# A change to a kernel

A Trainium2 kernel in raw Bass. Each change is traced through the code before it is run; then its result is given, and at the end why.

## The inputs

From the reference program:

~~~python
kernel_name = 'mk_macaron_d1_jaxref_r8_0dc3fc'
~~~

The reference program's inputs, by name, type and shape:

~~~text
L0_attn_hidden_states: float32 [16, 256, 128]
L0_attn_Wq: float32 [128, 128]
L0_attn_Wk: float32 [128, 128]
L0_attn_Wv: float32 [128, 128]
L0_attn_Wo: float32 [128, 128]
L0_ffn_gate_w: float32 [8, 128]
L0_ffn_expert_bias: float32 [8]
L0_ffn_w1: float32 [8, 128, 352]
L0_ffn_w2: float32 [8, 352, 128]
L0_ffn_w3: float32 [8, 128, 352]
~~~

## The kernel

This version passes the check below. Parts that the changes do not touch are left out, as marked.

~~~python
from contextlib import ExitStack
import concourse.bass as bass
import numpy as np
from concourse import mybir
P = 128
BATCH, SEQ, D = 16, 256, 128
HEADS, HD = 16, 8
PAIRS = HEADS // 2
EXPERTS, HIDDEN, TOP_K = 8, 352, 2
TILES = BATCH * SEQ // P
HALVES = 2
TH = TILES // HALVES
NB = BATCH // HALVES
NT = TOP_K * TH + EXPERTS - 1
NP = TOP_K * TH // 2
NS = EXPERTS - 1
NL = NP + NS
HC = -(-HIDDEN // P)
HT = HIDDEN - (HC - 1) * P
WROW = 2 * HIDDEN + HC * D
WRING = 4
LN_EPS = 1e-5
FAR = 1e30
TWO_ONES = float(np.uint32(0x3F803F80).view(np.float32))
RG = TH // 4
RING = 4
XR = 16
LEAD = 5
BESIDE = 4
KT = TOP_K * TH
NTERM = 7
STACK = HD * NTERM
ROWS = 64
F32, BF16, I32 = mybir.dt.float32, mybir.dt.bfloat16, mybir.dt.int32
ALU, ACT, AX = mybir.AluOpType, mybir.ActivationFunctionType, mybir.AxisListType
C_ID, C_BEFORE, C_ONES = 0, P, 2 * P
C_REV = 3 * P
C_STEP = C_REV + EXPERTS
C_TILE = C_STEP + TH
C_SEG = C_TILE + NL
C_PART = C_SEG + EXPERTS * TH
C_TOK = C_PART + 1
C_IOTA = C_TOK + KT
C_END = C_IOTA + P
def constants():
# ... lines 46 to 53 left out
    c[:, C_SEG:C_PART] = np.tile(np.arange(TH) > 0, EXPERTS)
# ... lines 55 to 58 left out
def wait(eng, sem, value):
    if value > 0:
        eng.wait_ge(sem, value)
def aside(sides, i):
    for side, ticks, settle in sides:
        advance(side, ticks, i)
        if i == settle:
            for _ in side:
                pass
def advance(side, ticks, i):
    for _ in range(ticks(i)):
        next(side, None)
def build(nc, x, xt, wq, wk, wv, wo, gate, bias, experts, consts, out):
    with ExitStack() as ctx:
        def sb(name, shape, dt=F32):
            return ctx.enter_context(nc.sbuf_tensor(name, shape, dt))
        def sem(name):
            return ctx.enter_context(nc.semaphore(name))
        X = sb("X", [P, TILES, D])
        CT = sb("CT", [P, C_END])
        WR = sb("WR", [P, WRING, WROW])
        GATE = sb("GATE", [P, EXPERTS])
        BIAS = sb("BIAS", [P, EXPERTS])
# ... lines 82 to 84 left out
        mean, var, rstd, rough = ([sb(f"{n}{h}", [P, TH]) for h in range(HALVES)]
                                  for n in ("mean", "var", "rstd", "rough"))
        shift = [sb(f"shift{h}", [P, TH]) for h in range(HALVES)]
        amean, arstd = sb("amean", [P, TILES]), sb("arstd", [P, TILES])
        msum, mdiff, msq, rr = (sb(n, [P, TH]) for n in ("msum", "mdiff", "msq", "rr"))
# ... lines 90 to 114 left out
        rows = sb("rows", [P, TOP_K, TH, D])
# ... lines 116 to 129 left out
        ye = sb("ye", [P, RING, 2, D])
        routed_rows = [nc.dram_tensor(f"routed_rows{h}", [TOP_K * TH * P, D], F32).ap() for h in range(HALVES)]
        slots_out = [nc.dram_tensor(f"slots_out{h}", [NT * P, D], F32).ap() for h in range(HALVES)]
        WQ, WK, WV, WO = (sb(n, [P, D]) for n in ("WQ", "WK", "WV", "WO"))
# ... lines 134 to 137 left out
        QS = [sb(f"QS{q}", [P, PAIRS, SEQ], BF16) for q in range(3)]
        KS = [sb(f"KS{q}", [P, PAIRS, SEQ], BF16) for q in range(3)]
        V1 = [sb(f"V1_{q}", [P, 2, HEADS, 32]) for q in range(4)]
        PT = sb("PT", [P, 4, 2, 2, SEQ])
# ... lines 142 to 147 left out
        scratch = nc.dram_tensor("stacks", [2, 2, 2, PAIRS, HD, NTERM, SEQ], BF16).ap()
        banks = ctx.enter_context(nc.psum_tensor("banks", [P, 8, 512], F32))
        PS = [banks[:, b, :] for b in range(8)]
        MAXIMA = (PS[3], PS[4], PS[7])
# ... lines 152 to 170 left out
        s_y, s_ye = sem("s_y"), sem("s_ye")
        s_st = [sem(f"s_st{r}") for r in range(RING)]
        GC = 4
        s_gath = [[sem(f"s_gath{h}_{c}") for c in range(GC)] for h in range(HALVES)]
        s_comb = sem("s_comb")
        s_out = sem("s_out")
        s_xa, s_at, s_ate, s_qk, s_v, s_ve = (sem(n) for n in ("s_xa", "s_at", "s_ate", "s_qk", "s_v", "s_ve"))
        s_hi, s_res, s_mid, s_lo = (sem(n) for n in ("s_hi", "s_res", "s_mid", "s_lo"))
        s_wr = [sem(f"s_wr{q}") for q in range(2)]
        s_stack = [[sem(f"s_stack{q}_{c}") for c in range(2)] for q in range(3)]
        s_mrow = [sem(f"s_mrow{q}") for q in range(3)]
        s_s, s_max, s_nm, s_nmt, s_nmte = (sem(n) for n in ("s_s", "s_max", "s_nm", "s_nmt", "s_nmte"))
        s_sc, s_exp2, s_av, s_ove = (sem(n) for n in ("s_sc", "s_exp2", "s_av", "s_ove"))
        s_ot, s_on, s_ont, s_onte, s_proj, s_add = (sem(n) for n in ("s_ot", "s_on", "s_ont", "s_onte",
                                                                     "s_proj", "s_add"))
        s_wa, s_vzero = sem("s_wa"), sem("s_vzero")
        chain = [0]
        def link(eng, ins):
            chain[0] += 1
            ins.then_inc(s_dve, 1)
            eng.wait_ge(s_dve, chain[0])
        block = ctx.enter_context(nc.Block())
        def norm_stats(eng, h, tiles, mean, added=0):
            for t in range(0, TH, 4):
                wait(eng, s_add, min(added, 1) * (h * TH + t + 4) // 2)
                for i in range(t, t + 4):
                    chain[0] += 1
                    eng.bn_stats(stats6[:, i, :], tiles[:, i, :]).then_inc(s_dve, 1)
                yield
            yield from norm_sums(eng, h, slice(0, TH), mean)
        def norm_sums(eng, h, t, mean):
            eng.wait_ge(s_dve, chain[0])
            link(eng, eng.tensor_tensor(msum[:, t], stats6[:, t, 1], stats6[:, t, 4], ALU.add))
            link(eng, eng.tensor_tensor(mdiff[:, t], stats6[:, t, 1], stats6[:, t, 4], ALU.subtract))
            link(eng, eng.tensor_tensor(var[h][:, t], stats6[:, t, 2], stats6[:, t, 5], ALU.add))
            yield
            link(eng, eng.tensor_scalar(mean, msum[:, t], 0.5, None, ALU.mult))
            link(eng, eng.scalar_tensor_tensor(msq[:, t], mdiff[:, t], 0.25, mdiff[:, t], ALU.mult, ALU.mult))
            link(eng, eng.tensor_scalar(var[h][:, t], var[h][:, t], 1.0 / D, LN_EPS, ALU.mult, ALU.add))
            eng.tensor_tensor(var[h][:, t], var[h][:, t], msq[:, t], ALU.add).then_inc(s_var, 1)
            yield
        def norm_root(eng, n, h, t, rstd):
            yield
            eng.wait_ge(s_pow, n + 1)
            if n == 0:
                link(eng, eng.reciprocal(rough[h][:, t], rough[h][:, t]))
            link(eng, eng.tensor_tensor(rr[:, t], rough[h][:, t], rough[h][:, t], ALU.mult))
            link(eng, eng.scalar_tensor_tensor(rr[:, t], rr[:, t], -0.5, var[h][:, t], ALU.mult, ALU.mult))
            link(eng, eng.scalar_tensor_tensor(rstd, rr[:, t], 1.5, rough[h][:, t], ALU.add, ALU.mult))
            yield
        def finish(eng, n, h, *chunks):
            per = TH // GC
            for c in chunks:
                combine_part(eng, h, h, c)
                yield
                for i in range(c * per, (c + 1) * per):
                    eng.wait_ge(s_comb, GC * h + c + 1)
                    chain[0] += 1
                    eng.bn_stats(stats6[:, i, :], X[:, h * TH + i, :]).then_inc(s_dve, 1)
                yield
            t = tiles_of_chunks(*chunks)
            tiles = slice(h * TH + t.start, h * TH + t.stop)
            yield from norm_sums(eng, h, t, amean[:, tiles])
            yield from norm_root(eng, n, h, t, arstd[:, tiles])
        def tiles_of_chunks(*chunks):
            return slice(chunks[0] * TH // GC, (chunks[-1] + 1) * TH // GC)
        def route_norm(eng, n, h, added=0):
            yield from norm_stats(eng, h, X[:, h * TH:(h + 1) * TH, :], mean[h][:], added)
            yield from norm_root(eng, n, h, slice(0, TH), rstd[h][:])
            link(eng, eng.scalar_tensor_tensor(shift[h][:], mean[h][:], -1.0, rstd[h][:], ALU.mult, ALU.mult))
        def route_vector(eng, g, h):
            xh = X[:, h * TH:(h + 1) * TH, :]
            eng.wait_ge(s_lge, (1, 2, 2 + NB, 2 + BATCH)[g])
# ... lines 244 to 284 left out
            wait(eng, s_xr, rows_made(g))
            wait(eng, s_xv, TH * int(g == 3))
            eng.tensor_tensor(factor[:], coef[:], over_k(rstd), ALU.mult).then_inc(s_coef, 1)
            eng.tensor_tensor(offset[:], coef[:], over_k(shift), ALU.mult).then_inc(s_coef, 1)
# ... lines 289 to 377 left out
        def raw_logits(eng, h, where):
            flat = rows[:].rearrange("p k t d -> p (k t d)")
            for i in range(TH):
                c = EXPERTS * (i + 1 - h)
                if i % (TH // (HALVES - h)) == 0:
                    eng.wait_ge(s_xtr[2 * h + i // (TH // 2)], 16)
                last = eng.matmul(where[:, c:c + EXPERTS], flat[:, (h * TH + i) * P:(h * TH + i + 1) * P], GATE[:],
                                  start=True, stop=True)
            if h == 0:
                eng.wait_ge(s_const, 32)
                last = eng.matmul(where[:, 0:EXPERTS], ones, GATE[:], start=True, stop=True)
            last.then_inc(s_lg, 1)
# ... lines 390 to 431 left out
        def rows_made(g):
            return KT * g - TH * int(g == 3)
        def rows_vector(eng):
            eng.wait_ge(s_coef, 2 * 3)
            eng.wait_ge(s_comb, GC * HALVES)
            for t in range(TH):
                eng.tensor_scalar(rows[:, 1, t, :], X[:, t, :], factor[:, 1, t:t + 1], offset[:, 1, t:t + 1],
                                  ALU.mult, ALU.add).then_inc(s_xv, 1)
                if t % 4 == 3:
                    yield
        def first_rows_sync(eng):
            for i in range(3, KT, 4):
                eng.wait_ge(s_xr, i + 1)
                rows_store(eng, 0, i, xn)
        def last_rows_sync(eng):
            for k, c in ((0, 0), (0, 1), (0, 2), (1, 0), (0, 3), (1, 1), (1, 2), (1, 3)):
                if k == 0:
                    eng.wait_ge(s_xr, rows_made(2) + 4 * c + 4)
                    rows_store(eng, 0, 4 * c + 3, xn)
                else:
                    eng.wait_ge(s_xv, 4 * c + 4)
                    rows_store(eng, 0, TH + 4 * c + 3, rows[:, 1])
            weights(eng, HALVES * NL)
            for c in range(RG):
                eng.wait_ge(s_xn[c], 16 * TOP_K * 3)
            weights(eng, HALVES * NL + 1)
        def rows_store(eng, h, i, made):
            t = i % TH
            eng.dma_start(routed_rows[h].rearrange("(t p) d -> p t d", p=P)[:, i - 3:i + 1, :],
                          made[:, t - 3:t + 1, :]).then_inc(s_xn[t // 4], 16)
        def root_gpsimd(eng, n, h, t=slice(0, TH)):
            eng.wait_ge(s_var, n + 1)
            eng.tensor_tensor(rough[h][:, t], var[h][:, t], half_power[:, t], ALU.pow).then_inc(s_pow, 1)
        def load_of(i):
            g, j = i // NL, i % NL
            if j % 3 == 2:
                return g, NP + j // 3, 1, (2 * NP + j // 3) * P
            l = j - (j + 1) // 3
            return g, l, 2, 2 * l * P
        def landed(i):
            return 16 * sum(load_of(k)[2] for k in range(i % XR, i + 1, XR))
        def stored(i):
            return 16 * sum(load_of(k)[2] for k in range(i % RING, i + 1, RING))
        def gathers_in(eng, g):
            h = g % HALVES
            eng.wait_ge(s_idx, g + 1)
            for c in range(RG):
                eng.wait_ge(s_xn[c], 16 * TOP_K * (g + 1))
            for i in range(g * NL, (g + 1) * NL):
                _, l, w, row = load_of(i)
                wait(eng, s_xt, i - XR + 1)
                for a in range(w):
# ... lines 484 to 487 left out
                    yield
        def gathers_out(eng, g):
            for n in range(KT):
                gather_out(eng, g, n)
                yield
        def gather_out(eng, g, n):
            h, t, k = g % HALVES, n // TOP_K, n % TOP_K
            if n == 0:
                eng.wait_ge(s_lg, 2)
                for r in range(RING):
                    eng.wait_ge(s_st[r], stored((g + 1) * NL - 1 - (((g + 1) * NL - 1 - r) % RING)))
            if n % (KT // GC) == 0:
                wait(eng, s_comb, GC * (g - 1) + n * GC // KT + 1)
            eng.indirect_dma_start(rows[:, k, t, :], None, slots_out[h],
                                   bass.IndirectOffsetOnAxis(ap=slot[h][:, k, t:t + 1], axis=0))\
               .then_inc(s_gath[h][t * GC // TH], 16)
        def combine_part(eng, g, h, c):
            per = TH // GC
            eng.wait_ge(s_gath[h][c], 16 * TOP_K * per * (g // HALVES + 1))
            a, b = (rows[:, k, c * per:(c + 1) * per, :] for k in range(TOP_K))
            xc = X[:, h * TH + c * per:h * TH + (c + 1) * per, :]
            link(eng, eng.tensor_tensor(a, a, b, ALU.add))
            eng.scalar_tensor_tensor(xc, a, 0.5, xc, ALU.mult, ALU.add).then_inc(s_comb, 1)
        def combine(eng, g, h):
            for c in range(GC):
                combine_part(eng, g, h, c)
                yield
        def weights(eng, i):
            g, l, w, row = load_of(i)
            if l == 0:
                eng.wait_ge(s_expert, g + 1)
            e = eng.value_load(expert[g % HALVES][0:1, l:l + 1], min_val=0, max_val=EXPERTS - 1)
            wait(eng, s_y, i - WRING + 1)
            if i % (HALVES * NL) in range(2, WRING):
                eng.wait_ge(s_xt, i - 1)
            eng.dma_start(WR[:, i % WRING, :], experts[bass.ds(e, 1), :, :].squeeze(0))\
               .then_inc(s_wl[i % WRING], 16)
        def expert_sync(eng, first, last, *sides, begun=0):
            lag = 2
            def rows_out(i):
                g, l, w, row = load_of(i)
                eng.wait_ge(s_ye, i + 1)
                for a in range(w):
                    eng.dma_start(slots_out[g % HALVES][row + a * P:row + (a + 1) * P, :], ye[:, i % RING, a, :])\
                       .then_inc(s_st[i % RING], 16)
# ... lines 533 to 538 left out
        def tail_bank(i):
            return PS[7] if HALVES * NL <= i < HALVES * NL + BESIDE else PS[6]
        def expert_tensor(eng, first, last, *sides, between=()):
            def turn(i):
                g, l, w, row = load_of(i)
                eng.wait_ge(s_xe[i % XR], landed(i))
                wait(eng, s_xte, i)
                for a in range(w):
                    done = eng.transpose(PS[0][:, a * P:(a + 1) * P], xe[:, i % XR, a, :], ident)
                done.then_inc(s_xt, 1)
# ... lines 549 to 574 left out
            def down(i):
                g, l, w, row = load_of(i)
                eng.wait_ge(s_hidtail, i + 1)
                eng.wait_ge(s_hid, i + 1)
                wait(eng, s_ye, i)
                for a in range(w):
                    for c in range(HC):
# ... lines 582 to 597 left out
        def expert_scalar(eng, first, last, *sides, between=()):
            def turned(i):
                g, l, w, row = load_of(i)
                eng.wait_ge(s_xt, i + 1)
                wait(eng, s_u3, i - 1)
                eng.copy(xeT[:, i % 2, 0:w * P], PS[0][:, 0:w * P]).then_inc(s_xte, 1)
            turned(first)
            for i in range(first, last + 1):
# ... lines 606 to 612 left out
                    eng.activation(act1[0:HT, i % 2, 2 * n:3 * n], tail_bank(i)[0:HT, 0:n], ACT.Silu).then_inc(s_acttail, 1)
                if i + 1 < last:
                    turned(i + 1)
                aside(between, i)
                if i > first:
                    g, l, w, row = load_of(i - 1)
                    r = (i - 1) % RING
                    eng.wait_ge(s_y, i)
                    wait(eng, s_st[r], stored(i - 1 - RING))
                    eng.copy(ye[:, r, 0:w, :].rearrange("p a d -> p (a d)"), PS[1][:, 0:w * D]).then_inc(s_ye, 1)
                aside(sides, i)
        def expert_vector(eng, first, last, *sides):
            for i in range(first, last):
                g, l, w, row = load_of(i)
                n = w * P
                eng.wait_ge(s_acttail, i + 1)
                wait(eng, s_y, i - 1)
                eng.tensor_tensor(hidT[0:HT, i % 2, 2 * n:3 * n], tail_bank(i)[0:HT, n:2 * n],
                                  act1[0:HT, i % 2, 2 * n:3 * n],
                                  ALU.mult).then_inc(s_hidtail, 1)
                eng.wait_ge(s_u3, i + 1)
                eng.wait_ge(s_act, i + 1)
                eng.tensor_tensor(hidT[:, i % 2, 0:2 * n], PS[3 + 2 * (i % 2)][:, 0:2 * n], act1[:, i % 2, 0:2 * n],
                                  ALU.mult).then_inc(s_hid, 1)
                aside(sides, i)
        scale = float(HD) ** -0.5
        def maxima_of(n, u):
            m, pair = n + 1 + (u >= 3), (u + 5) % PAIRS
            return (m, pair) if 1 <= m < BATCH else None
        def turn_normed(eng, m, bank):
            for i in range(2):
                last = eng.transpose(bank[:, i * P:(i + 1) * P], xa[:, i, :], ident)
            last.then_inc(s_at, 1)
        def queries_keys(eng, m, bank):
            eng.wait_ge(s_ate, m + 1)
            for part, w in enumerate((WQ, WK)):
                last = eng.matmul(bank[:, part * SEQ:(part + 1) * SEQ], w[:], xaT[:], start=True, stop=True)
            last.then_inc(s_qk, 1)
        def value_rows(eng, m, bank):
            eng.wait_ge(s_res, m + 1)
            for kt in range(2):
                last = eng.matmul(bank[:, kt * P:(kt + 1) * P], xaT[:, kt * P:(kt + 1) * P], WV[:],
                                  start=True, stop=True)
            last.then_inc(s_v, 1)
        def copy_turned(eng, m, bank):
            eng.wait_ge(s_at, m + 1)
            wait(eng, s_v, m)
            eng.copy(xaT[:], bank[:, 0:SEQ]).then_inc(s_ate, 1)
        def split_high(eng, m, bank):
            eng.wait_ge(s_qk, m + 1)
            if m >= 2:
                eng.wait_ge(s_wr[m % 2], 64 * (m // 2))
            eng.copy(split[m % 2][:, :, 0, :], bank[:, :].rearrange("p (s n) -> p s n", s=2)).then_inc(s_hi, 1)
        def split_middle(eng, m):
            eng.wait_ge(s_res, m + 1)
            eng.copy(split[m % 2][:, :, 1, :], resid[:, :, :]).then_inc(s_mid, 1)
        def copy_values(eng, m, bank):
            eng.wait_ge(s_v, m + 1)
            wait(eng, s_av, PAIRS // 2 * (m - 3))
            eng.copy(V1[m % 4][:, :, :, 0:HD],
                     bank[:, 0:2 * P].rearrange("p (k a d) -> p k a d", k=2, d=HD)).then_inc(s_ve, 1)
        def split_rest(eng, m, bank):
            eng.wait_ge(s_hi, m + 1)
            wait(eng, s_lo, m)
            eng.tensor_tensor(resid[:], bank[:, :].rearrange("p (s n) -> p s n", s=2),
                              split[m % 2][:, :, 0, :], ALU.subtract).then_inc(s_res, 1)
        def split_low(eng, m):
            eng.wait_ge(s_mid, m + 1)
            eng.tensor_tensor(split[m % 2][:, :, 2, :], resid[:], split[m % 2][:, :, 1, :],
                              ALU.subtract).then_inc(s_lo, 1)
        def largest(eng, f):
            pair, e = f // 2 % PAIRS, f % 2
            eng.wait_ge(s_s, f + 1)
            eng.tensor_reduce(mx[:, :, e, pair], maxima_bank(f)[:, :].rearrange("p (q n) -> p q n", q=2),
                              AX.X, ALU.max).then_inc(s_max, 1)
        def maxima_bank(f):
            return PS[7] if f < 2 * PAIRS else MAXIMA[f % 3]
# ... lines 690 to 709 left out
        def prologue_scalar(eng):
            for m in range(2):
                copy_turned(eng, m, PS[7])
                yield
                split_high(eng, m, PS[7])
                yield
                split_middle(eng, m)
                copy_values(eng, m, PS[7])
                yield
# ... lines 719 to 731 left out
        def prologue_sync(eng):
            split_out(eng, 0)
            yield
            stack(eng, 0, 0)
            yield
            split_out(eng, 1)
            yield
            stack(eng, 0, 1)
            yield
            for c in range(2):
                stack(eng, 1, c)
                yield
        def turn_maxima(eng):
            for qt in range(2):
                last = eng.transpose(PS[6][0:4 * PAIRS, :].bitcast(BF16)[:, qt * P:(qt + 1) * P],
                                     nm[:, qt, :], identb[:])
            last.then_inc(s_nmt, 1)
        def copy_maxima(eng):
            eng.copy(nmT[:], PS[6][0:4 * PAIRS, :].bitcast(BF16)[:, 0:SEQ]).then_inc(s_nmte, 1)
        def negate_maxima(eng):
            m4 = mx[:].rearrange("p q e r -> p q (e r)")
            n4 = nm[:].rearrange("p q (t m) -> p q t m", t=2)
            link(eng, eng.tensor_scalar(n4[:, :, 0, :], m4, -1.0, None, ALU.mult))
            eng.scalar_tensor_tensor(n4[:, :, 1, :], m4, -1.0, n4[:, :, 0, :], ALU.mult,
                                     ALU.subtract).then_inc(s_nm, 1)
# ... lines 757 to 772 left out
        def opening_scalar(eng):
            eng.wait_ge(s_nmt, 1)
            copy_maxima(eng)
            copy_turned(eng, 2, PS[5])
            split_high(eng, 2, PS[5])
            split_middle(eng, 2)
            copy_values(eng, 2, PS[5])
# ... lines 780 to 842 left out
        def keep_pace(eng, products, where=PS[4]):
            for _ in range(products):
                eng.matmul(where[:, 0:D], ident, WO[:], start=True, stop=True)
        def turn_values(eng, n, qt):
            eng.wait_ge(s_ove, 2 * n)
            if qt == 0:
                eng.wait_ge(s_ve, min(n + 4, BATCH))
                eng.wait_ge(s_nmte, min(n + 2, BATCH))
                wait(eng, s_add, n - 1)
            else:
                eng.wait_ge(s_on, 2 * n - 1)
            for c in range(HEADS // 4):
                last = eng.transpose(PS[6][:, c * P:(c + 1) * P], oT[:, c, qt * P:(qt + 1) * P], ident)
            last.then_inc(s_ot, 1)
        def turn_out(eng, n):
            eng.wait_ge(s_on, 2 * n)
            for qt in range(2):
                last = eng.transpose(PS[6][:, qt * P:(qt + 1) * P], on[:, qt, :], ident)
            last.then_inc(s_ont, 1)
        def project(eng, n):
            eng.wait_ge(s_onte, n)
            for qt in range(2):
                last = eng.matmul(PS[6][:, qt * P:(qt + 1) * P], onT[:, qt * P:(qt + 1) * P], WO[:],
                                  start=True, stop=True)
            last.then_inc(s_proj, 1)
# ... lines 868 to 886 left out
        def ending_scalar(eng):
            read_values(eng, BATCH - 1, 1)
            raw_turned(eng, BATCH - 2)
            yield
            raw_read(eng, BATCH - 2)
            yield
            copy_out(eng, BATCH)
            yield
            raw_turned(eng, BATCH - 1)
            yield
            raw_read(eng, BATCH - 1)
            yield
        def ending_vector(eng):
            for qt in range(2):
                normalise(eng, BATCH, qt)
                yield
            add_out(eng, BATCH)
            yield
        def turn_raw(eng, m):
            eng.wait_ge(s_add, m + 1)
            eng.wait_ge(s_ve, min(m + 5, BATCH))
            eng.wait_ge(s_nmte, min(m + 3, BATCH))
            for i in range(2):
                last = eng.transpose(PS[6][:, SEQ + i * P:SEQ + (i + 1) * P], X[:, 2 * m + i, :], ident)
            last.then_inc(s_rt, 1)
        def gate_raw(eng, m):
            eng.wait_ge(s_rte, m + 1)
            eng.wait_ge(s_res, min(m + 6, BATCH))
            for i in range(2):
                c = SEQ + i * EXPERTS
                last = eng.matmul(PS[6][:, c:c + EXPERTS], xrT[:, i * P:(i + 1) * P], GATE[:], start=True, stop=True)
            last.then_inc(s_lg, 1)
        def largest_scores(eng, todo, e):
# ... lines 920 to 923 left out
            if pair % 4 == 0 and e == 0:
                eng.wait_ge(s_stack[q][pair // 4], 64 * (m // 3 + 1))
            wait(eng, s_max, f if f < 2 * PAIRS else max(f - 2, 2 * PAIRS))
            rows = slice(ROWS * e, ROWS * e + STACK)
            eng.matmul(maxima_bank(f)[:, 0:SEQ], QS[q][rows, pair, 0:P], KS[q][rows, pair, :], start=True, stop=True)
# ... lines 929 to 932 left out
        def head_scores(eng, n, u, k):
            e, q, f = 1 - k, n % 3, 2 * (PAIRS * n + u) + k
            wait(eng, s_exp2, f - 2)
            rows = slice(ROWS * e, ROWS * e + STACK + 2)
            eng.matmul(PS[f % 3][:, 0:SEQ], KS[q][rows, u, 0:P], QS[q][rows, u, :], start=True, stop=True)
            yield
            eng.matmul(PS[f % 3][:, SEQ:2 * SEQ], KS[q][rows, u, P:2 * P], QS[q][rows, u, :],
                       start=True, stop=True).then_inc(s_sc, 1)
            yield
        def values(eng, n, g):
            eng.wait_ge(s_exp2, 2 * (PAIRS * n + 2 * g + 2))
            if g == 0:
                eng.wait_ge(s_ve, n + 1 if n > 0 else 3)
            if g % 2 == 0:
                wait(eng, s_ove, 2 * n + g // 2)
            for kt in range(2):
                for j in range(4):
                    u, e = 2 * g + j // 2, j % 2
                    last = eng.matmul(PS[5][32 * j:32 * j + 32, (g % 2) * SEQ:(g % 2 + 1) * SEQ],
                                      V1[n % 4][:, kt, 4 * g + j, :], PT[:, u % 4, e, kt, :],
                                      start=kt == 0, stop=kt == 1, tile_position=(0, 32 * j))
            last.then_inc(s_av, 1)
        def attention_scalar(eng, side, ticks):
            opening_scalar(eng)
            for n in range(BATCH):
                ahead, nxt, now, done = (0 <= n + 3 < BATCH, 0 <= n + 1 < BATCH, 0 <= n < BATCH, 0 <= n - 1 < BATCH)
                for u in range(PAIRS):
                    if now:
                        wait(eng, s_av, PAIRS // 2 * n + u // 2 - 1)
                        for k in range(2):
                            f = 2 * (PAIRS * n + u) + k
                            eng.wait_ge(s_sc, f + 1)
                            eng.activation(PT[:, u % 4, 1 - k].rearrange("p t n -> p (t n)"), PS[f % 3], ACT.Exp,
                                           scale=scale).then_inc(s_exp2, 1)
                    if u == 1 and done:
                        read_values(eng, n - 1, 1)
                    if u == 5 and now:
                        read_values(eng, n, 0)
                    if u == 0 and ahead:
                        copy_turned(eng, n + 3, PS[6])
                    if u == 0 and n >= 2:
                        raw_turned(eng, n - 2)
                    if u == 1 and ahead:
                        split_high(eng, n + 3, PS[6])
                    if u == 2 and ahead:
                        split_middle(eng, n + 3)
                        copy_values(eng, n + 3, PS[6])
                    if u == 2 and n >= 2:
                        raw_read(eng, n - 2)
                    if u == 3 and nxt:
                        eng.wait_ge(s_nmt, n + 2)
                        if n >= 0:
                            eng.wait_ge(s_mrow[n % 3], 32 * (n // 3 + 1))
                        copy_maxima(eng)
                    if u == 6 and done:
                        copy_out(eng, n)
                    advance(side, ticks, PAIRS * n + u)
        def copy_out(eng, n):
            eng.wait_ge(s_ont, n)
            wait(eng, s_proj, n - 1)
            eng.copy(onT[:], PS[6][:, 0:SEQ]).then_inc(s_onte, 1)
        def raw_turned(eng, m):
            eng.wait_ge(s_rt, m + 1)
            eng.wait_ge(s_lg, m + 2)
            eng.copy(xrT[:], PS[6][:, SEQ:2 * SEQ]).then_inc(s_rte, 1)
        def raw_read(eng, m):
            eng.wait_ge(s_lg, m + 3)
            c = EXPERTS * (1 + 2 * m)
            eng.copy(raw[:, c:c + 2 * EXPERTS], PS[6][:, SEQ:SEQ + 2 * EXPERTS]).then_inc(s_lge, 1)
        def read_values(eng, n, i):
            eng.wait_ge(s_av, PAIRS // 2 * n + 2 * (i + 1))
            wait(eng, s_ot, 2 * n)
            eng.copy(oT[:, 2 * i:2 * i + 2, :].rearrange("p c n -> p (c n)"), PS[5][:, :]).then_inc(s_ove, 1)
        def normed_pair(eng, n):
            wait(eng, s_at, n)
            for i in range(2):
                t = 2 * n + i
                eng.tensor_scalar(xa[:, i, :], X[:, t, :], amean[:, t:t + 1], arstd[:, t:t + 1],
                                  ALU.subtract, ALU.mult).then_inc(s_xa, 1)
        def attention_vector(eng, *sides):
            opening_vector(eng)
            for n in range(BATCH):
                ahead, nxt, now, done = (0 <= n + 3 < BATCH, 0 <= n + 1 < BATCH, 0 <= n < BATCH, 0 <= n - 1 < BATCH)
                for u in range(PAIRS):
                    if u == 2 and ahead:
                        split_rest(eng, n + 3, PS[6])
                    todo = maxima_of(n, u)
                    if todo is not None:
                        m, pair = todo
                        for e in range(2):
                            f = 2 * (PAIRS * m + pair) + e
                            if pair == 0 and e == 0:
                                wait(eng, s_nm, m)
                            largest(eng, f)
                    if u == 2 and ahead:
                        split_low(eng, n + 3)
                    if u == 2 and nxt:
                        eng.wait_ge(s_max, 2 * PAIRS * (n + 2))
                        wait(eng, s_nmt, n + 1)
                        negate_maxima(eng)
                    if u in (4, 5) and done:
                        normalise(eng, n, u - 4)
                    if u == 6 and 0 <= n + 4 < BATCH:
                        normed_pair(eng, n + 4)
                    if u == 7 and done:
                        add_out(eng, n)
                    aside(sides, PAIRS * n + u)
        def normalise(eng, n, qt):
            eng.wait_ge(s_ot, 2 * n - 1 + qt)
            sums = PS[6][:, :].rearrange("p (a c) -> p a c", c=32)
            link(eng, eng.reciprocal(rsum[:, qt, :], sums[:, :, HD]))
            wait(eng, s_ont, n - 1)
            eng.tensor_tensor(on[:, qt, :].rearrange("p (a d) -> p a d", d=HD), sums[:, :, 0:HD],
                              rsum[:, qt, :].unsqueeze(2).to_broadcast([P, HEADS, HD]),
                              ALU.mult).then_inc(s_on, 1)
        def add_out(eng, n):
            eng.wait_ge(s_proj, n)
            xb = X[:, 2 * n - 2:2 * n, :]
            eng.tensor_tensor(xb, PS[6][:, 0:SEQ].rearrange("p (q n) -> p q n", q=2), xb,
                              ALU.add).then_inc(s_add, 1)
# ... lines 1053 to 1079 left out
        def stack(eng, m, c):
            q, w = m % 3, m % 2
            eng.wait_ge(s_wr[w], 64 * (m // 2 + 1))
            wait(eng, s_sc, 2 * (PAIRS * (m - 3) + 4 * (c + 1)))
            pairs = slice(4 * c, 4 * c + 4)
            for e in range(2):
                for side, dst in ((0, QS[q]), (1, KS[q])):
                    eng.dma_start(dst[ROWS * e:ROWS * e + STACK, pairs, :],
                                  scratch[w, side, e, pairs].rearrange("r d t n -> (d t) r n"))\
                       .then_inc(s_stack[q][c], 16)
        def expert_gpsimd(eng, g, ahead, first, second, results, roots):
            ins, more, outs = gathers_in(eng, g), gathers_in(eng, g + 1), gathers_out(eng, g)
            for n in range(ahead):
                for load, *root in roots:
                    if load < 0 and n == 4:
                        root_gpsimd(eng, *root)
                next(ins)
            for j in range(2 * NL):
                wait(eng, s_xt, g * NL + j + 1)
                for load, *root in roots:
                    if j == load:
                        root_gpsimd(eng, *root)
                for _ in range(first(j)):
                    next(ins, None)
                for _ in range(second(j)):
                    next(more, None)
                for _ in range(results(j)):
                    next(outs, None)
            for _ in more:
                pass
            return outs
        def spread(*parts):
            return lambda j: sum(counts[j % len(counts)] for start, end, *counts in parts if start <= j < end)
        VECTOR = (15, 0, 3, 3, 3, 15, 3, 3, 3, 2, 1, 1, 1, 19, 0, 1)
        SCALAR = (0, 17, 0, 0, 0, 0, 24, 3, 4, 3, 3, 4, 3, 3, 4, 2)
        TENSOR = (0, 0, 0, 0, 0, 39, 0, 0, 0, 0, 0, 33, 0, 2)
        AHEAD_TENSOR = 10 * (0,) + (1, 1, 0, 0, 0) + 8 * (1,)
        AHEAD_TENSOR_MID = 10 * (0,) + (1, 1, 1, 1, 0) + 8 * (1,)
        AHEAD_SCALAR = 10 * (0,) + (1, 1, 0, 0)
        AHEAD_SCALAR_MID = 10 * (0,) + (1, 1, 1, 1)
        AHEAD_VECTOR = 7 * (0,) + (2, 2, 3, 1, 1, 1, 1, 0) + 8 * (2,)
        VECTOR_LAST = (1, 1, 1, 3, 16, 0, 4, 4, 16, 3, 3, 3, 2, 2, 1, 19, 1)
        SCALAR_LAST = (0, 0, 0, 0, 0, 17, 0, 0, 0, 24) + 8 * (4,)
        TENSOR_LAST = 8 * (0,) + (39,) + 5 * (0,) + (33, 2)
        FINISH_VECTOR = 18 * (0,) + (1, 1, 1, 1, 2)
        def in_loads(first, loads):
            return lambda i: int(first <= i < first + loads)
        def by_load(g, table):
            return lambda i: table[i - g * NL] if 0 <= i - g * NL < len(table) else 0
        def late(g, ticks, *loads):
            return lambda i: ticks * int(i - g * NL in loads)
        def spans(*parts):
            return lambda i: sum(ticks for first, last, ticks in parts if first <= i <= last)
        @block.sync
        def _(sp):
# ... lines 1135 to 1141 left out
            for part in range(2):
                sp.wait_ge(s_xtr[part], 16)
            sp.dma_start(rows[:].rearrange("p k t d -> p (k t d)")[:, TH * P:], xt[:, TH * P:]).then_inc(s_xtr[2], 16)
            sp.dma_start(X[:, TH:TILES, :], xv[:, TH:TILES, :]).then_inc(s_x[2], 16)
            for w, a in ((WQ, wq), (WK, wk), (WV, wv), (WO, wo)):
# ... lines 1147 to 1153 left out
            for h in range(HALVES):
                for c in range(GC):
                    tiles = slice(h * TH + c * TH // GC, h * TH + (c + 1) * TH // GC)
                    sp.wait_ge(s_comb, GC * (HALVES + h) + c + 1)
                    sp.dma_start(ov[:, tiles, :], X[:, tiles, :]).then_inc(s_out, 16)
            sp.wait_ge(s_out, 16 * HALVES * GC)
        @block.gpsimd
        def _(pool):
            pool.memset(half_power[:], -0.5).then_inc(s_half, 1)
            pool.wait_ge(s_half, 1)
            for q in range(3):
                for e in range(2):
                    pool.memset(KS[q][ROWS * e + STACK // 32 * 32:ROWS * (e + 1)].rearrange("p r n -> p (r n)")
                                .bitcast(F32), TWO_ONES).then_inc(s_vzero, 1)
                    pool.wait_ge(s_vzero, 2 * q + e + 1)
            for q in range(4):
                pool.memset(V1[q][:, :, :, HD:32], 0.0).then_inc(s_vzero, 1)
            pool.wait_ge(s_vzero, 10)
            for q in range(4):
                pool.memset(V1[q][:, :, :, HD:HD + 1], 1.0).then_inc(s_vzero, 1)
            pool.wait_ge(s_vzero, 14)
            outs = expert_gpsimd(pool, 0, 12, spread((0, 14, 2)),
                                 spread((16, NL + 3, 2), (NL + 6, NL + 14, 1), (NL + 14, NL + 20, 2)),
                                 spread((NL + 3, NL + 5, 3), (NL + 5, NL + 6, 2), (NL + 6, NL + 14, 1),
                                        (NL + 20, 2 * NL, 2)),
                                 ((-1, 1, 1), (NL + 9, 2, 0, tiles_of_chunks(0)), (2 * NL - 1, 3, 0, tiles_of_chunks(1))))
            for n in range(KT // 2 + 6, KT):
                wait(pool, s_max, 2 * (n - KT // 2) + 4)
                next(outs)
                if n == 3 * KT // 4 + 3:
                    root_gpsimd(pool, 4, 0, tiles_of_chunks(2))
            outs = gathers_out(pool, 1)
            for n in range(KT):
                wait(pool, s_exp2, (4, 72)[n // (KT // 2)] + 2 * (n % (KT // 2)))
                if n == 10:
                    root_gpsimd(pool, 5, 0, tiles_of_chunks(3))
                next(outs)
                if n % (KT // 2) == KT // 2 - 1:
                    c = n // (KT // 2) * 2
                    root_gpsimd(pool, 6 + n // (KT // 2), 1, tiles_of_chunks(c, c + 1))
            root_gpsimd(pool, 8, 0)
            outs = expert_gpsimd(pool, 2, 6, spread((0, 17, 2)),
                                 spread((16, NL + 3, 3, 3, 2), (NL + 3, 2 * NL, 1)),
                                 spread((NL + 3, 2 * NL, 2)), ((4, 9, 1),))
            for _ in outs:
                pass
            for _ in gathers_out(pool, 3):
                pass
        @block.scalar
        def _(act):
# ... lines 1204 to 1209 left out
            act.wait_ge(s_var, 1)
            act.activation(rough[0][:], var[0][:], ACT.Sqrt).then_inc(s_pow, 1)
            act.wait_ge(s_lg, 1)
            act.copy(raw[:, 0:EXPERTS * (TH + 1)], PS[7][:, 0:EXPERTS * (TH + 1)]).then_inc(s_lge, 1)
            side = route_scalar(act, 0)
            for _ in range(17):
                next(side)
            act.wait_ge(s_lg, 2)
            act.copy(raw[:, EXPERTS * (TH + 1):], PS[0][:, 0:EXPERTS * TH]).then_inc(s_lge, 1)
            for _ in side:
                pass
# ... lines 1221 to 1258 left out
        def _(dve):
            side = route_norm(dve, 0, 0)
            for part in range(2):
                dve.wait_ge(s_x[part], 16)
                next(side)
                next(side)
                if part == 0:
                    dve.wait_ge(s_iota, 16)
                    link(dve, dve.tensor_copy(tokb[:], CT[:, C_TOK:C_IOTA]))
                    link(dve, dve.tensor_copy(count[:], CT[:, C_IOTA:C_END].unsqueeze(2).to_broadcast([P, P, KT])))
            next(side)
            next(side)
            dve.wait_ge(s_const, 32)
            link(dve, dve.tensor_copy(identb[:], ident))
            for _ in side:
                pass
            for _ in route_vector(dve, 0, 0):
                pass
            dve.wait_ge(s_x[2], 16)
            second = chained(route_norm(dve, 1, 1), route_vector(dve, 1, 1))
            for _ in range(7):
                next(second)
            ahead = chained(finish(dve, 2, 0, 0), prologue_vector(dve))
            done = finish(dve, 3, 0, 1)
            expert_vector(dve, 0, HALVES * NL,
                          (second, by_load(0, VECTOR), NL - 2),
                          (done, by_load(1, FINISH_VECTOR), -1), (ahead, by_load(1, AHEAD_VECTOR), -1))
            for _ in ahead:
                pass
            for _ in done:
                pass
            side, made = chained(route_norm(dve, 8, 0, 1), route_vector(dve, 2, 0)), rows_vector(dve)
            attention_vector(dve, (finish(dve, 4, 0, 2), lambda i: 2 * int(2 <= i <= 4), 5),
                             (finish(dve, 5, 0, 3), spans((8, 9, 1), (12, 13, 1), (20, 20, 2)), 2 * PAIRS + 5),
                             (finish(dve, 6, 1, 0, 1), spans((16, 17, 1), (24, 25, 1), (32, 33, 1), (36, 36, 2)),
                              4 * PAIRS + 5),
                             (finish(dve, 7, 1, 2, 3), spans((48, 49, 1), (56, 57, 1), (64, 65, 1), (68, 68, 2)),
                              8 * PAIRS + 5),
                             (made, spans((124, 124, 1), (125, 125, 2), (126, 126, 1)), None),
                             (side, spans((72, 73, 1), (80, 81, 1), (88, 89, 1), (96, 96, 3), (97, 97, 1), (104, 104, 12),
                                     (106, 107, 1), (109, 109, 1), (111, 113, 1), (114, 114, 2), (115, 115, 3),
                                     (116, 116, 13), (118, 119, 2), (120, 121, 3), (122, 123, 2), (125, 125, 2)), PAIRS * (BATCH - 1) + 6))
            second = chained(route_norm(dve, 9, 1, 1), route_vector(dve, 3, 1))
            done = combine(dve, 2, 0)
            expert_vector(dve, HALVES * NL, 2 * HALVES * NL, (ending_vector(dve), by_load(2, (1, 1, 1)), -1),
                          (second, by_load(2, VECTOR_LAST), 3 * NL - 2),
                          (done, late(3, 1, 12, 17, 22), -1))
# ... lines 1306 to 1309 left out
def chained(*programs):
    for p in programs:
        yield from p
def kernel(L0_attn_hidden_states, L0_attn_Wq, L0_attn_Wk, L0_attn_Wv, L0_attn_Wo, L0_ffn_gate_w,
# ... lines 1314 to 1316 left out
    def turned(w):
        return np.ascontiguousarray(np.asarray(w).T)
    def by_parity(w):
        w = np.asarray(w).reshape(PAIRS, 2, HD, D)
        return np.ascontiguousarray(w.transpose(3, 1, 0, 2).reshape(D, D))
    def by_expert(w1, w2, w3):
        w1, w2, w3 = (np.asarray(w) for w in (w1, w2, w3))
        rows = np.zeros((EXPERTS, P, WROW), np.float32)
        rows[:, :, 0:HIDDEN] = w1
        rows[:, :, HIDDEN:2 * HIDDEN] = w3
        for c in range(HC):
            part = w2[:, c * P:(c + 1) * P, :]
            rows[:, 0:part.shape[1], 2 * HIDDEN + c * D:2 * HIDDEN + (c + 1) * D] = part
        return rows
# ... lines 1331 to 1339 left out
    aps = {n: nc.dram_tensor(f"in_{n}", a.shape, mybir.dt.from_np(a.dtype), kind="ExternalInput").ap()
           for n, a in arrays.items()}
    out = nc.dram_tensor("out_0", [BATCH * SEQ, D], F32, kind="ExternalOutput").ap()
# ... lines 1343 to 1346 left out
~~~

## The check

Each version is built for the chip and then run in the instruction-level simulator with its race detector on. The run must end, and the outputs must be finite and agree with the reference within bounds. A version can fail by a data race, a semaphore race, a deadlock, NaN or inf, wrong values, a read of memory that it has not written, or a refusal by the build. The simulator fills memory that was never written with NaN and refuses most reads of bytes that still belong to an earlier tile. The race detector takes semaphore waits and drains, with what follows from them, as order. Queue order serves between TensorE's matmuls and transposes, except in the row-tile case below; on another engine it does not order a compute instruction's write after an earlier compute instruction's read, whatever the distance. It also counts as data races, when nothing orders them, two engines on one PSUM bank and 32-partition quadrant, reads included; two matmuls from different row tiles of one tiling mode into one bank and quadrant; and two Pool instructions in which different Q7 cores both read or both write the same 16 partitions, the cores being counted from each operand's start partition. A wait on an engine's compute instruction covers its earlier compute instructions. Most reads of SBUF or PSUM bytes last written under another tensor's name are refused, padding included.

## Change 1, to the kernel above

~~~diff
--- before.py
+++ after.py
@@ -184,6 +184,7 @@
         s_ot, s_on, s_ont, s_onte, s_proj, s_add = (sem(n) for n in ("s_ot", "s_on", "s_ont", "s_onte",
                                                                      "s_proj", "s_add"))
         s_wa, s_vzero = sem("s_wa"), sem("s_vzero")
+        s_ready, s_pair = sem("s_ready"), sem("s_pair")
         chain = [0]
         def link(eng, ins):
             chain[0] += 1
@@ -209,20 +210,26 @@
             link(eng, eng.tensor_scalar(var[h][:, t], var[h][:, t], 1.0 / D, LN_EPS, ALU.mult, ALU.add))
             eng.tensor_tensor(var[h][:, t], var[h][:, t], msq[:, t], ALU.add).then_inc(s_var, 1)
             yield
-        def norm_root(eng, n, h, t, rstd):
+        def norm_root(eng, n, h, t, rstd, ready=0):
             yield
             eng.wait_ge(s_pow, n + 1)
             if n == 0:
                 link(eng, eng.reciprocal(rough[h][:, t], rough[h][:, t]))
             link(eng, eng.tensor_tensor(rr[:, t], rough[h][:, t], rough[h][:, t], ALU.mult))
             link(eng, eng.scalar_tensor_tensor(rr[:, t], rr[:, t], -0.5, var[h][:, t], ALU.mult, ALU.mult))
-            link(eng, eng.scalar_tensor_tensor(rstd, rr[:, t], 1.5, rough[h][:, t], ALU.add, ALU.mult))
+            last = eng.scalar_tensor_tensor(rstd, rr[:, t], 1.5, rough[h][:, t], ALU.add, ALU.mult)
+            if ready:
+                last.then_inc(s_ready, 1)
+                eng.wait_ge(s_ready, ready)
+            else:
+                link(eng, last)
             yield
         def finish(eng, n, h, *chunks):
             per = TH // GC
             for c in chunks:
-                combine_part(eng, h, h, c)
-                yield
+                if n < 4:
+                    combine_part(eng, h, h, c)
+                    yield
                 for i in range(c * per, (c + 1) * per):
                     eng.wait_ge(s_comb, GC * h + c + 1)
                     chain[0] += 1
@@ -231,7 +238,7 @@
             t = tiles_of_chunks(*chunks)
             tiles = slice(h * TH + t.start, h * TH + t.stop)
             yield from norm_sums(eng, h, t, amean[:, tiles])
-            yield from norm_root(eng, n, h, t, arstd[:, tiles])
+            yield from norm_root(eng, n, h, t, arstd[:, tiles], n - 1)
         def tiles_of_chunks(*chunks):
             return slice(chunks[0] * TH // GC, (chunks[-1] + 1) * TH // GC)
         def route_norm(eng, n, h, added=0):
@@ -507,7 +514,16 @@
             a, b = (rows[:, k, c * per:(c + 1) * per, :] for k in range(TOP_K))
             xc = X[:, h * TH + c * per:h * TH + (c + 1) * per, :]
             link(eng, eng.tensor_tensor(a, a, b, ALU.add))
-            eng.scalar_tensor_tensor(xc, a, 0.5, xc, ALU.mult, ALU.add).then_inc(s_comb, 1)
+            eng.tensor_tensor(xc, a, xc, ALU.add).then_inc(s_comb, 1)
+        def combine_gpsimd(eng, h, c):
+            per = TH // GC
+            eng.wait_ge(s_gath[h][c], 16 * TOP_K * per)
+            eng.wait_ge(s_comb, GC * h + c)
+            a, b = (rows[:, k, c * per:(c + 1) * per, :] for k in range(TOP_K))
+            xc = X[:, h * TH + c * per:h * TH + (c + 1) * per, :]
+            eng.tensor_tensor(a, a, b, ALU.add).then_inc(s_pair, 1)
+            eng.wait_ge(s_pair, GC * h + c - 1)
+            eng.tensor_tensor(xc, a, xc, ALU.add).then_inc(s_comb, 1)
         def combine(eng, g, h):
             for c in range(GC):
                 combine_part(eng, g, h, c)
@@ -619,7 +635,8 @@
                     r = (i - 1) % RING
                     eng.wait_ge(s_y, i)
                     wait(eng, s_st[r], stored(i - 1 - RING))
-                    eng.copy(ye[:, r, 0:w, :].rearrange("p a d -> p (a d)"), PS[1][:, 0:w * D]).then_inc(s_ye, 1)
+                    eng.activation(ye[:, r, 0:w, :].rearrange("p a d -> p (a d)"), PS[1][:, 0:w * D], ACT.Copy,
+                                   scale=0.5).then_inc(s_ye, 1)
                 aside(sides, i)
         def expert_vector(eng, first, last, *sides):
             for i in range(first, last):
@@ -952,6 +969,45 @@
                                       V1[n % 4][:, kt, 4 * g + j, :], PT[:, u % 4, e, kt, :],
                                       start=kt == 0, stop=kt == 1, tile_position=(0, 32 * j))
             last.then_inc(s_av, 1)
+        def attention_gpsimd(eng, *sides):
+            for n in range(BATCH):
+                for u in range(PAIRS):
+                    if u == 2 and n + 3 < BATCH:
+                        split_low(eng, n + 3)
+                    if u == 6 and n + 4 < BATCH:
+                        eng.wait_ge(s_ready, (3, 4, 5, 5, 6, 6)[n // 2])
+                        normed_pair(eng, n + 4)
+                    if u in (0, 3, 5):
+                        wait(eng, s_exp2, 2 * (PAIRS * n + u))
+                    aside(sides, PAIRS * n + u)
+        def first_results(eng, outs):
+            combine_gpsimd(eng, 0, 2)
+            yield
+            next(outs)
+            yield
+            root_gpsimd(eng, 4, 0, tiles_of_chunks(2))
+            for _ in outs:
+                yield
+            combine_gpsimd(eng, 0, 3)
+            yield
+            root_gpsimd(eng, 5, 0, tiles_of_chunks(3))
+            yield
+        def third_root(eng):
+            root_gpsimd(eng, 8, 0)
+            yield
+        def second_results(eng):
+            for n, _ in enumerate(gathers_out(eng, 1)):
+                if n == 11:
+                    combine_gpsimd(eng, 1, 0)
+                if n == 27:
+                    combine_gpsimd(eng, 1, 2)
+                yield
+                if n % (KT // 2) == KT // 2 - 1:
+                    yield
+                    c = n // (KT // 2) * 2
+                    combine_gpsimd(eng, 1, c + 1)
+                    yield
+                    root_gpsimd(eng, 6 + n // (KT // 2), 1, tiles_of_chunks(c, c + 1))
         def attention_scalar(eng, side, ticks):
             opening_scalar(eng)
             for n in range(BATCH):
@@ -1024,16 +1080,12 @@
                             if pair == 0 and e == 0:
                                 wait(eng, s_nm, m)
                             largest(eng, f)
-                    if u == 2 and ahead:
-                        split_low(eng, n + 3)
                     if u == 2 and nxt:
                         eng.wait_ge(s_max, 2 * PAIRS * (n + 2))
                         wait(eng, s_nmt, n + 1)
                         negate_maxima(eng)
                     if u in (4, 5) and done:
                         normalise(eng, n, u - 4)
-                    if u == 6 and 0 <= n + 4 < BATCH:
-                        normed_pair(eng, n + 4)
                     if u == 7 and done:
                         add_out(eng, n)
                     aside(sides, PAIRS * n + u)
@@ -1177,21 +1229,12 @@
                                  spread((NL + 3, NL + 5, 3), (NL + 5, NL + 6, 2), (NL + 6, NL + 14, 1),
                                         (NL + 20, 2 * NL, 2)),
                                  ((-1, 1, 1), (NL + 9, 2, 0, tiles_of_chunks(0)), (2 * NL - 1, 3, 0, tiles_of_chunks(1))))
-            for n in range(KT // 2 + 6, KT):
+            for n in range(KT // 2 + 6, 3 * KT // 4 + 2):
                 wait(pool, s_max, 2 * (n - KT // 2) + 4)
                 next(outs)
-                if n == 3 * KT // 4 + 3:
-                    root_gpsimd(pool, 4, 0, tiles_of_chunks(2))
-            outs = gathers_out(pool, 1)
-            for n in range(KT):
-                wait(pool, s_exp2, (4, 72)[n // (KT // 2)] + 2 * (n % (KT // 2)))
-                if n == 10:
-                    root_gpsimd(pool, 5, 0, tiles_of_chunks(3))
-                next(outs)
-                if n % (KT // 2) == KT // 2 - 1:
-                    c = n // (KT // 2) * 2
-                    root_gpsimd(pool, 6 + n // (KT // 2), 1, tiles_of_chunks(c, c + 1))
-            root_gpsimd(pool, 8, 0)
+            attention_gpsimd(pool, (first_results(pool, outs), spans((0, 7, 1), (11, 11, 1)), 12),
+                             (second_results(pool), spans((13, 30, 1), (31, 31, 1), (36, 52, 1), (61, 61, 1)), 62),
+                             (third_root(pool), in_loads(90, 1), 90))
             outs = expert_gpsimd(pool, 2, 6, spread((0, 17, 2)),
                                  spread((16, NL + 3, 3, 3, 2), (NL + 3, 2 * NL, 1)),
                                  spread((NL + 3, 2 * NL, 2)), ((4, 9, 1),))
@@ -1288,12 +1331,10 @@
             for _ in done:
                 pass
             side, made = chained(route_norm(dve, 8, 0, 1), route_vector(dve, 2, 0)), rows_vector(dve)
-            attention_vector(dve, (finish(dve, 4, 0, 2), lambda i: 2 * int(2 <= i <= 4), 5),
-                             (finish(dve, 5, 0, 3), spans((8, 9, 1), (12, 13, 1), (20, 20, 2)), 2 * PAIRS + 5),
-                             (finish(dve, 6, 1, 0, 1), spans((16, 17, 1), (24, 25, 1), (32, 33, 1), (36, 36, 2)),
-                              4 * PAIRS + 5),
-                             (finish(dve, 7, 1, 2, 3), spans((48, 49, 1), (56, 57, 1), (64, 65, 1), (68, 68, 2)),
-                              8 * PAIRS + 5),
+            attention_vector(dve, (finish(dve, 4, 0, 2), spans((1, 3, 1), (4, 4, 2)), 5),
+                             (finish(dve, 5, 0, 3), spans((9, 11, 1), (12, 12, 2)), PAIRS + 5),
+                             (finish(dve, 6, 1, 0, 1), spans((27, 27, 1), (31, 33, 1), (34, 34, 2)), 4 * PAIRS + 3),
+                             (finish(dve, 7, 1, 2, 3), spans((54, 54, 1), (58, 62, 1)), 8 * PAIRS),
                              (made, spans((124, 124, 1), (125, 125, 2), (126, 126, 1)), None),
                              (side, spans((72, 73, 1), (80, 81, 1), (88, 89, 1), (96, 96, 3), (97, 97, 1), (104, 104, 12),
                                      (106, 107, 1), (109, 109, 1), (111, 113, 1), (114, 114, 2), (115, 115, 3),
~~~

### Trace

1. Hunks in order.
 - Semaphores `s_ready` and `s_pair` are added.
 - `norm_root` gains `ready`: its last op increments `s_ready` and waits on it instead of going through `link`.
 - `finish` combines on Vector only for n < 4, and passes `n - 1` as ready.
 - `combine_part` drops the 0.5. `combine_gpsimd` is new and touches rows, X, `s_gath`, `s_pair` and `s_comb`.
 - `expert_scalar` writes `ye` with an ACT.Copy at scale 0.5.
 - `attention_gpsimd`, `first_results`, `third_root` and `second_results` are new.
 - `attention_vector` loses `split_low` and `normed_pair`.
 - The Pool program is rewired; the finish schedules on Vector move.

2. Scaling. Does each routed result meet 0.5 exactly once? `ye` is now 0.5·y, slots_out carries it, and both combines do a+b then `xc, a, xc, ALU.add`. Halving is a power of two, so the value agrees. `ye` has one printed writer, the changed one. Copy from PSUM to SBUF with an immediate scale is an ordinary ACTIVATE (the Trainium skill, ScalarE page: out = func(scale·in + bias)). Closed.

3. Operands on Pool. `split_low` reads resid and split and writes split. `copy_turned` and `split_high` keep the PSUM reads on other engines; resid is fed by `split_rest`, and `scratch` DMAs move split, so split is no PSUM tensor. The declaration of resid is left out. `normed_pair` uses X, amean, arstd and xa; `combine_gpsimd` uses rows and X. No `PS[...]` operand reaches Pool, which the skill's PSUM page forbids. All start at partition 0, so each core stays in its own 16 partitions.

4. Values of `s_pair`: `GC * h + c - 1`. The calls in order are (0,2), (0,3), (1,0), (1,1), (1,2), (1,3), giving 1, 2, 3, 4, 5, 6. Each matches its own increment, so the second add reads a finished `a`.

5. `s_comb` has two incrementing engines. Vector makes 1 and 2 in `finish(2)` and `finish(3)`. Pool waits `GC * h + c` = 2, 3, 4, 5, 6, 7 before making 3 to 8. Vector waits for 8 in `finish(7)` (GC+3+1) before its ninth. The increments form one chain; no wait can be met by a different one.

6. `s_xa` and `s_lo` also change engine. The first Pool pair is 4, behind `wait(eng, s_at, n)` = 4; that transpose of pair 3 had to follow Vector's pairs (the `s_xa` wait of `turn_normed` is left out). The first Pool `split_low` is m=3, behind `s_mid` 4, behind `s_res` 4, behind Vector's `wait(eng, s_lo, m)` = 3. Ordered.

7. `s_ready`. finish n = 2..7 gives 1..6. Pool's table `(3, 4, 5, 5, 6, 6)[n // 2]` for n = 0..11: pairs 4,5 are tiles 8–11, chunk 2 of half 0, finish 4, value 3. Pairs 6,7 need 4. Pairs 8–11 are chunks 0,1 of half 1, value 5. Pairs 12–15 need 6. Each matches. In the expert phase `finish(2)` uses its six ticks by NL+9 (2+2+3), while `finish(3)` begins at NL+18, so value 1 precedes 2.

8. Gathers before attention. Results in `expert_gpsimd`: 6+2+8+6 = 22, then n = 22..25, leaving 26..31. Their largest wait is `s_max` 22. In the loop, n=0,u=0 begins with batch 1 pair 5, so the opening already supplies 16+10 = 26.

9. `first_results`: i=0 combine(0,2), whose gathers 16..23 are issued. i=1 gather 26; i=2 root 4 then gather 27; i=3..6 gathers 28..31; i=7 combine(0,3); i=11 root 5. Vector `finish(4)`: i=1 statistics with `s_comb` 3; i=2 sums; i=3 `s_var` 5; i=4 waits `s_pow` 5. Pool thus blocks at i=2 until Vector's i=3. Can Vector get there? Its i=2 needs `s_hi` 4 and `s_lo` 3, and Pool issued `split_low(3)` before the side. Its i=3 needs batch 2 scores, prepared in the opening. No cycle. `finish(5)`: i=9 needs `s_comb` 4 (Pool i=7); i=11 gives `s_var` 6 to Pool's i=11; i=12 gets `s_pow` 6.

10. `second_results`: gather n at i=13+n up to n=15 at 28; combine(1,0) at 24, when gathers 0..7 are out; i=29 empty; i=30 combine(1,1); i=31 root 6 and gather 16. i=36..50 gathers 17..31, with combine(1,2) at 46; 51 empty; 52 combine(1,3); 61 root 7. Gathers n=16 and 24 wait `s_comb` 3 and 4, already made. Vector `finish(6)`: i=27 needs 5, i=31 needs 6, i=33 `s_var` 7, i=34 `s_pow` 7. Pool waits at 31 for Vector's 33: slots 32 and 33 need batch 5 (`split_low(5)` at 18) and pair 7 (Pool i=30). At i=34 `split_rest(7)` needs `s_lo` 7, from Pool i=26. No cycle. `finish(7)`: 54 and 58 need 7 and 8; 60 `s_var` 8; 62 `s_pow` 8 from Pool 61. Done before pair 12 at 70.

11. `third_root` at 90: Vector's `route_norm(8)` uses ticks 72, 73, 80, 81, 88, 89, so `s_var` 9 comes at 89 and `s_pow` 9 is wanted at 96. Closed.

12. Pool's own waits `2 * (PAIRS * n + u)` on `s_exp2` refer to earlier slots only. The scores of slot 8(n+1)+3 need the stack from `split_low(n+3)` at 8n+2, far enough behind.

13. Is resid or split raced? Vector overwrites resid only after `wait(eng, s_lo, m)`, now Pool's read done; `s_mid` precedes it, so ScalarE's read is covered too. Pool's write of split slot m%2 follows `s_mid`, after `split_high` on ScalarE, which waited `s_wr`. Ordered.

14. Is X raced by Pool's writes? Earlier readers made the routed rows; `gathers_in` waits all `s_xn` for both halves on Pool. Later readers: `bn_stats` waits `s_comb`; `add_out` follows on Vector; `normed_pair` follows `s_ready`. `add_out` of a pair overwrites X only behind `s_proj`, which depends on that pair's `s_xa`. Rows chunks are regathered only after `s_comb`.

15. Waits lost from Vector: `s_mid`, `s_at` and, for the combines that moved to Pool, `s_gath`. `s_nm` no longer implies `s_mid`, but `split_middle` touches no PSUM and `split_high` is already covered by `s_hi`. `s_xa` no longer implies Vector's `normalise` reads of PS[6]; `turn_out` waits `s_on`, 2n on the same TensorE queue first. `add_out` came after `normed_pair` before as well, so `s_xa` never covered it. The issue point in `attention_tensor` is left out.

16. Forecast: no fault was found. The riskiest access is Pool's `normed_pair` reading amean and arstd from another engine; `eng.wait_ge(s_ready, (3, 4, 5, 5, 6, 6)[n // 2])` closes it. A pass is expected, with leftover risk in the unprinted tensor and sync programs.

Verdict before the run: it passes the check (chance of passing: 82 in 100).

### Result

The version passed the check. It also gave the right result on a Trainium2 chip.

## Why change 1 passed

A near version deadlocked:

~~~text
DeadlockException: Deadlock detected!
simulate(): machine quiescent with 20 timeline(s) still parked — deadlock:
  core 0 I-1210: parked on SemWait { wait: SyncWait { sync_type: semaphore, id: 204, ant_name: Some("s_nmte"), wait_mode: sem_ge_imm, wait_value: Some(14), wait_reg: None }, receive_overhead_ns: 0 }
  core 0 I-12524: parked on SemWait { wait: SyncWait { sync_type: semaphore, id: 112, ant_name: Some("s_pow"), wait_mode: sem_ge_imm, wait_value: Some(9), wait_reg: None }, receive_overhead_ns: 7 }
[cut]
~~~

From that version to this one:

~~~diff
--- before.py
+++ after.py
@@ -993,4 +993,7 @@
             root_gpsimd(eng, 5, 0, tiles_of_chunks(3))
             yield
+        def third_root(eng):
+            root_gpsimd(eng, 8, 0)
+            yield
         def second_results(eng):
             for n, _ in enumerate(gathers_out(eng, 1)):
@@ -1231,6 +1234,6 @@
                 next(outs)
             attention_gpsimd(pool, (first_results(pool, outs), spans((0, 7, 1), (11, 11, 1)), 12),
-                             (second_results(pool), spans((13, 30, 1), (31, 31, 1), (36, 52, 1), (61, 61, 1)), 62))
-            root_gpsimd(pool, 8, 0)
+                             (second_results(pool), spans((13, 30, 1), (31, 31, 1), (36, 52, 1), (61, 61, 1)), 62),
+                             (third_root(pool), in_loads(90, 1), 90))
             outs = expert_gpsimd(pool, 2, 6, spread((0, 17, 2)),
                                  spread((16, NL + 3, 3, 3, 2), (NL + 3, 2 * NL, 1)),
~~~

The easiest place to break was the root for `route_norm(dve, 8, 0, 1)`. Vector's first six ticks, at slots 72, 73, 80, 81, 88 and 89, end with `s_var` at 9. At slot 96 its side runs three ticks, and the second of them waits for `s_pow` 9.

`(third_root(pool), in_loads(90, 1), 90)` issues `root_gpsimd(eng, 8, 0)` on Pool at slot 90. It waits for `s_var` 9, which Vector reaches at slot 89, so it finishes without any Vector work from slot 96 on.

The near version put the root after all of `attention_gpsimd`. To get there Pool had to pass `split_low(eng, n + 3)` at slot 98, which waits for `s_mid` 16. That needs `s_res` 16, from Vector's `split_rest` at slot 98, behind the blocked slot 96. That closes a cycle.

The message shows this wait: I-12524 parked on `s_pow` 9. I-1210, parked on `s_nmte` 14, is likely a downstream wait of the sync engine, in `attention_sync`: the fourteenth copy follows `negate_maxima` at Vector's slot 98. Pool's own parked line is cut.

The deciding rule is that Pool and Vector each take their own queue in order, so a root that another engine awaits must not sit behind work that needs what that engine does after its wait.

The trace in hindsight. The forecast was right. Step 11 decided it: `s_var` 9 at slot 89, the root at 90, `s_pow` 9 wanted at 96. Step 12 supplies the neighbouring fact, the `s_exp2` waits that refer only to earlier slots. Steps 9 and 10 recount correctly: `s_pow` 5, 6, 7 and 8 are wanted at slots 4, 12, 34 and 62, with roots at 2, 11, 31 and 61. Step 6 leaned on the left-out `s_xa` wait and step 15 on `attention_tensor`; the passing run settles both for the simulator.

To carry over. When work moves onto another engine's queue in a software pipeline, place each result that a second engine awaits ahead of every instruction on that queue that needs the second engine's later slots; compare the slot numbers on both sides.
